# Graph layer: edge aggregation, gated update, attention, and routed expert MLP

A Trainium2 kernel in Tile, and a series of changes to it. Each change is traced through the code, then its result is given.

The kernel normalizes 3125 node rows in 25 tiles of 126, stores them in `xn_dram`, and splits them into `hi` and `lo` for the aggregation matmuls. The generator `find` sorts out the edges of each group of destination nodes and fills `rowT` and `keyT`, from which `build` makes one-hot factors and blocks of the adjacency matrix, in two alternating buffers. After the aggregation and a guarded path for edges that did not fit, the nodes pass through the gated update and attention. Routing then places rows in `xs_dram`, and expert blocks of 256 rows add their results into `acc_dram`. Dependency tracking on tiles places the semaphores, while `tc.issue_after` adds ordering on single engines.

## The inputs

The reference program's inputs, by name, type and shape:

~~~text
x: float32 [3125, 256]
src: int32 [103125]
dst: int32 [103125]
L0_gnn_W_rel: float32 [256, 512]
L0_gnn_b_rel: float32 [512]
L0_gnn_W_root: float32 [256, 512]
L0_gnn_W_ih: float32 [2048, 512]
L0_gnn_W_hh: float32 [2048, 512]
L0_gnn_b_ih: float32 [2048]
L0_gnn_b_hh: float32 [2048]
L0_gnn_W_fc: float32 [512, 256]
L0_gnn_b_fc: float32 [256]
L0_mix_kln_weight: float32 [8, 1, 32]
L0_mix_kln_bias: float32 [8, 1, 32]
L0_mix_vln_weight: float32 [8, 1, 32]
L0_mix_vln_bias: float32 [8, 1, 32]
L0_ffn_Wr: float32 [256, 8]
L0_ffn_br: float32 [8]
L0_ffn_ln_g: float32 [8, 256]
L0_ffn_ln_b: float32 [8, 256]
L0_ffn_W1: float32 [8, 256, 1024]
L0_ffn_b1: float32 [8, 1024]
L0_ffn_W2: float32 [8, 1024, 256]
L0_ffn_b2: float32 [8, 256]
~~~

## The kernel

This version passes the check below. Parts that the changes do not touch are left out, as marked.

~~~python
from contextlib import ExitStack
import concourse.bass as bass
import concourse.tile as tile
from concourse import mybir
from concourse.bass import ds
from concourse.masks import make_identity
from concourse._compat import with_exitstack
F32 = mybir.dt.float32
I32 = mybir.dt.int32
BF16 = mybir.dt.bfloat16
F32R = mybir.dt.float32r
AF = mybir.ActivationFunctionType
OP = mybir.AluOpType
AX = mybir.AxisListType
N = 3125
C = 256
P = 126
T = 25
LAST = N - (T - 1) * P
NP = T * P
TQ = 4
KC = C // 128
HEADS = 8
HC = C // HEADS
DH = 512
KH = DH // 128
NE = 8
HID = 1024
KF = HID // 128
LN_EPS = 1e-5
MIX_EPS = 1e-5
D = 6
NG = NP // D
GQ = 5
GP = NG // GQ
SB = 256
NX = N // SB + 1
NBLK = 2 * N // SB + NE
SURE = 2 * N // SB + NE // 2
R = -(-N // SB) * SB
ROW = C + NE + 1
XROWS = NE * R + SB
KS = 2 * KC + KF
G = 8
GE = 256
GH = GE // 128
DT = D * T
BANK = 3
AC = 252
NB = AC // (BANK * D)
TB = 5
FAR = 1 << 20
MAGIC = 12582912.0
NONE = 3e38
@with_exitstack
def gps_layer(
    ctx: ExitStack,
    tc: tile.TileContext,
    n_edges: int,
    x, src, dst,
    W_rel, b_rel, W_root, W_ihT, b_ih, b_hh, W_fc, b_fc,
    kln_w, kln_b, vln_w, vln_b,
    Wr, br, ln_g, ln_b, W1, b1, W2, b2,
    out,
):
    nc = tc.nc
    NCP = src.shape[1]
    ROWS = -(-(NP + 128) // 128) * 128
    const = ctx.enter_context(tc.tile_pool(name="const", bufs=1))
    main = ctx.enter_context(tc.tile_pool(name="main", bufs=1))
    gw = ctx.enter_context(tc.tile_pool(name="gw", bufs=1))
    stat = ctx.enter_context(tc.tile_pool(name="stat", bufs=4))
    psum = ctx.enter_context(tc.tile_pool(name="psum", bufs=1, space=bass.MemoryType.PSUM))
    dram = ctx.enter_context(tc.tile_pool(name="dram", bufs=1, space=bass.MemoryType.DRAM))
    def ps_tr():
        return psum.tile([128, 512], F32, tag="tr", name="ps_tr", bufs=2)
    def ps_mm():
        return psum.tile([128, 512], F32, tag="mm", name="ps_mm", bufs=3)
    def ps_o():
        return psum.tile([128, 512], F32, tag="o", name="ps_o", bufs=3)
    def rows_of(vec, n, parts):
        return bass.AP(tensor=vec.tensor, offset=vec.offset, ap=[[0, parts], [1, n]])
    xn_dram = dram.tile([NP, C], F32, name="xn_dram")
    xT_dram = dram.tile([128, KC, NP], F32, name="xT_dram")
    root_dram = dram.tile([128, KH, NP], F32, name="root_dram")
    agg_dram = dram.tile([ROWS, C], F32, name="agg_dram")
    xs_dram = dram.tile([XROWS, ROW], F32, name="xs_dram")
    acc_dram = dram.tile([N + 128, C], F32, name="acc_dram")
    ends_dram = dram.tile([NCP + GH, 128, 2], F32, name="ends_dram")
    def tiles_of(ap, t0, t1):
        return ap[t0 * P:t1 * P, :].rearrange("(t p) c -> p t c", p=P)
    def load_nodes(to, t0, t1):
        if t1 == T:
            nc.vector.memset(to[:, T - 1 - t0, :], 0.0)
            nc.sync.dma_start(to[:LAST, T - 1 - t0, :], x[(T - 1) * P:N, :])
            t1 = T - 1
        if t1 > t0:
            nc.sync.dma_start(to[:, :t1 - t0, :], tiles_of(x, t0, t1))
    aggT = main.tile([128, KC, NP], F32, name="aggT")
    edges = ExitStack()
    ep = edges.enter_context(tc.tile_pool(name="edges", bufs=1))
    rowT = ep.tile([128, NG, GH], BF16, name="rowT")
    keyT = ep.tile([128, NG, GH], BF16, name="keyT")
    hi = ep.tile([P, T, C], F32R, name="hi")
    lo = ep.tile([P, T, C], F32R, name="lo")
    two = ep.tile([128, 1, DT, GH], BF16, name="two")
    jp = edges.enter_context(tc.tile_pool(name="adj", bufs=2))
    A0 = jp.tile([P, T, AC], F32R, name="A0", bufs=1)
    nodes = ExitStack()
    np_ = nodes.enter_context(tc.tile_pool(name="nodes", bufs=1))
    xn = np_.tile([P, T, C], F32, name="xn")
    found = ExitStack()
    sp = found.enter_context(tc.tile_pool(name="find", bufs=1, side="right"))
    raw = sp.tile([128, 2, NCP], I32, name="raw")
    firsts = sp.tile([GP, NCP], I32, name="firsts")
    behind = sp.tile([128, NCP], I32, name="behind")
    nc.vector.memset(behind[96:, :], FAR)
    wroot = gw.tile([128, KC, DH], F32, name="wroot")
    def columns_of(ap, k, name):
        of = gw.tile([128, k], F32, name=name)
        nc.sync.dma_start(of, ap)
        return of
    for b in range(T // TB):
        load_nodes(xn[:, b * TB:(b + 1) * TB, :], b * TB, (b + 1) * TB)
        if b == 0:
            nc.sync.dma_start(raw[:, 0, :], dst)
            nc.sync.dma_start(raw[:, 1, :], src)
            nc.sync.dma_start(wroot, W_root.rearrange("(k p) m -> p k m", p=128))
            nc.sync.dma_start(firsts, dst[0:1, :].to_broadcast([GP, NCP]))
            brel = columns_of(b_rel, KH, "brel")
    nc.sync.dma_start(behind[:112, :], dst[1:113, :])
    nc.sync.dma_start(behind[111:127, :], dst[112:, :])
    nc.sync.dma_start(behind[127:, :NCP - 1], dst[0:1, 1:])
    ident = const.tile([128, 128], F32, name="ident")
    make_identity(nc, ident)
    cols = const.tile([128, 128], F32, name="cols")
    nc.gpsimd.iota(cols, pattern=[[1, 128]], base=0, channel_multiplier=0,
                   allow_small_or_imprecise_dtypes=True)
    part = const.tile([128, 1], F32, name="part")
    nc.gpsimd.iota(part, pattern=[[0, 1]], base=0, channel_multiplier=1,
                   allow_small_or_imprecise_dtypes=True)
    limit = sp.tile([GP, GQ], F32, name="limit")
    nc.gpsimd.iota(limit, pattern=[[D * GP, GQ]], base=0, channel_multiplier=D,
                   allow_small_or_imprecise_dtypes=True)
    ones = const.tile([128, 128], F32, name="ones")
    nc.vector.memset(ones, 1.0)
    eps = const.tile([128, 1], F32, name="eps")
    nc.vector.memset(eps, LN_EPS)
    two_f = sp.tile([128, DT], F32, name="two_f")
    nc.gpsimd.iota(two_f, pattern=[[1, DT]], base=0, channel_multiplier=0,
                   allow_small_or_imprecise_dtypes=True)
    def moments(srcs):
        n = len(srcs)
        mv = stat.tile([P, TB, 2], F32, name="mv")
        for i, ap in enumerate(srcs):
            st = stat.tile([P, 6], F32, name="bn")
            nc.vector.bn_stats(st, ap)
            nc.vector.bn_aggr(mv[:, i, :], st)
        rs = stat.tile([P, TB], F32, name="rs")
        nc.scalar.activation(rs[:, :n], mv[:, :n, 1], AF.Sqrt, bias=eps[:P])
        nc.vector.reciprocal(rs[:, :n], rs[:, :n])
        return mv, rs
    def layernorm(dst_ap, src_ap):
        mv, rs = moments([src_ap])
        nc.vector.tensor_scalar(dst_ap, src_ap, mv[:, 0, 0:1], rs[:, 0:1],
                                op0=OP.subtract, op1=OP.mult)
    def transposed(dst_ap, srcs):
        pt = ps_tr()
        for i, s in enumerate(srcs):
            nc.tensor.transpose(pt[:, i * P:(i + 1) * P], s, ident[:P, :P])
        nc.vector.tensor_copy(dst_ap, pt[:, :len(srcs) * P])
    kvbd = const.tile([128, KC, 128], F32, name="kvbd")
    wcol = gw.tile([128, 2, KC], F32, name="wcol")
    for i, ap in enumerate((kln_w, kln_b)):
        nc.sync.dma_start(wcol[:, i, :], ap.rearrange("(k p) -> p k", p=128))
    wrow = gw.tile([128, 2, KC, 128], F32, name="wrow")
    for i, ap in enumerate((vln_w, vln_b)):
        nc.sync.dma_start(wrow[:, i].rearrange("p k c -> p (k c)"), rows_of(ap, C, 128))
    bfc = gw.tile([P, 1, C], F32, name="bfc")
    nc.sync.dma_start(bfc[:, 0, :], rows_of(b_fc, C, P))
    bg = columns_of(b_ih, 4 * KH, "bg").rearrange("p (g k) -> p g k", g=4)
    bg2 = columns_of(b_hh, 4 * KH, "bg2").rearrange("p (g k) -> p g k", g=4)
    wr = gw.tile([128, KC, NE], F32, name="wr")
    nc.sync.dma_start(wr, Wr.rearrange("(k p) e -> p k e", p=128))
    brb = gw.tile([P, 1, NE], F32, name="brb")
    nc.sync.dma_start(brb[:, 0, :], rows_of(br, NE, P))
    small = gw.tile([128, KS, NE], F32, name="small")
    ofs = [columns_of(ap, NE * k, f"of{k}{i}")
           for i, (ap, k) in enumerate(((ln_g, KC), (ln_b, KC), (b1, KF)))]
    total_i = const.tile([128, 1], I32, name="total_i")
    def find():
        rows = sp.tile([128, NCP // 128 + 1, 128, 2], F32, name="rows", tag="both")
        nr = -(-NCP // 128)
        nf, left = NCP // 128, NCP % 128
        nc.gpsimd.memset(rows[:, nf, :, 0], float(FAR))
        nc.gpsimd.memset(rows[:, nf, :, 1], 0.0)
        for i in range(2):
            ends = sp.tile([128, NCP], F32, name="ends", tag="ends", bufs=2)
            nc.scalar.copy(ends, raw[:, i, :])
            for r in range(0, nr, 4):
                pt = ps_tr()
                m = min(4, nr - r)
                for j in range(m):
                    w = min(128, NCP - 128 * (r + j))
                    nc.tensor.transpose(pt[:w, 128 * j:128 * j + 128],
                                        ends[:, 128 * (r + j):128 * (r + j) + w], ident)
                whole_ = m if NCP >= 128 * (r + m) else m - 1
                if whole_:
                    nc.scalar.copy(rows[:, r:r + whole_, :, i],
                                   pt[:, :whole_ * 128].rearrange("p (r e) -> p r e", e=128))
                if whole_ < m:
                    nc.scalar.copy(rows[:left, r + whole_, :, i],
                                   pt[:left, whole_ * 128:m * 128])
        nc.scalar.dma_start(ends_dram[:nf * 128, :, :].rearrange("(r p) e o -> p r e o", p=128),
                            rows[:, :nf, :, :])
        nc.scalar.dma_start(ends_dram[nf * 128:, :, :], rows[:left + GH, nf, :, :])
        below = sp.tile([GP, GQ], F32, name="below")
        scr = sp.tile([GP, NCP], F32, name="scr", tag="ends", bufs=2)
        for q in range(GQ):
            nc.vector.tensor_scalar(scr, firsts, limit[:, q:q + 1], None, op0=OP.is_lt, op1=OP.add,
                                    accum_out=below[:, q:q + 1])
        at = sp.tile([GP, GQ], F32, name="at")
        nc.vector.tensor_scalar(at, below, -1.0, 0.0, op0=OP.add, op1=OP.max)
        at_i = sp.tile([GP, GQ], I32, name="at_i")
        pins.append(nc.vector.tensor_copy(at_i, at))
        near = sp.tile([GP, GQ, 128, 2], F32, name="near", tag="near")
        for q in range(GQ):
            nc.gpsimd.indirect_dma_start(
                out=near[:, q].rearrange("p e o -> p (e o)"), out_offset=None,
                in_=ends_dram.rearrange("n e o -> n (e o)"),
                in_offset=bass.IndirectOffsetOnAxis(ap=at_i[:, q:q + 1], axis=0))
        yield
        for q in range(GQ):
            nc.vector.tensor_scalar(scr[:, :128], near[:, q, :, 0], limit[:, q:q + 1], None,
                                    op0=OP.is_lt, op1=OP.add, accum_out=below[:, q:q + 1])
        begin_i = sp.tile([GP, GQ], I32, name="begin_i")
        nc.vector.scalar_tensor_tensor(begin_i, at, 128.0, below, op0=OP.mult, op1=OP.add)
        both = sp.tile([GP, GQ, GE, 2], F32, name="both", tag="both")
# ... lines 239 to 245 left out
        st_ = sp.tile([GP, GQ, GE], F32, name="st_", tag="near")
        full = sp.tile([128, GQ], F32, name="full")
# ... lines 248 to 260 left out
        wrong = const.tile([128, 2], F32, name="wrong")
        order = sp.tile([128, NCP], F32, name="order", tag="ends", bufs=2)
# ... lines 263 to 267 left out
        total_f = const.tile([128, 1], F32, name="total_f")
        nc.vector.tensor_reduce(total_f, pw[:, :2], AX.X, OP.add)
        off = const.tile([128, 1], F32, name="off")
        nc.vector.tensor_scalar(off, total_f, 1.0, float(FAR), op0=OP.min, op1=OP.mult)
        nc.vector.tensor_copy(total_i, total_f)
        for q in range(GQ):
            pt = ps_tr()
            for o, of in enumerate((g_src, key)):
                for h in range(GH):
                    nc.tensor.transpose(pt[:, (o * GH + h) * GP:(o * GH + h + 1) * GP],
                                        of[:, q, h * 128:h * 128 + 128], ident[:GP, :GP])
            nc.scalar.copy(rowT[:, q * GP:(q + 1) * GP, :],
                           pt[:, :GH * GP].rearrange("p (h g) -> p g h", h=GH))
            nc.vector.tensor_scalar(keyT[:, q * GP:(q + 1) * GP, :],
                                    pt[:, GH * GP:2 * GH * GP].rearrange("p (h g) -> p g h", h=GH),
                                    off, None, op0=OP.add)
    def norm(b):
        s = slice(TB * b, TB * b + TB)
        mv, rs = moments([xn[:, t, :] for t in range(s.start, s.stop)])
        for i, t in enumerate(range(s.start, s.stop)):
            normed = nc.vector.tensor_scalar(xn[:, t, :], xn[:, t, :], mv[:, i, 0:1], rs[:, i:i + 1],
                                             op0=OP.subtract, op1=OP.mult)
        nc.scalar.copy(hi[:, s, :], xn[:, s, :])
        nc.sync.dma_start(tiles_of(xn_dram, s.start, s.stop), xn[:, s, :])
        return normed
    def root(t0):
        ts = range(t0, min(T, t0 + TQ))
        n = len(ts) * P
        xt = np_.tile([128, KC, TQ * P], F32, name="xt", bufs=2)
        for k in range(KC):
            pt = ps_tr()
            for i, t in enumerate(ts):
                nc.tensor.transpose(pt[:, i * P:(i + 1) * P], xn[:, t, 128 * k:128 * k + 128],
                                    ident[:P, :P])
            nc.scalar.copy(xt[:, k, :n], pt[:, :n])
        nc.sync.dma_start(xT_dram[:, :, t0 * P:t0 * P + n], xt[:, :, :n])
        for m in range(KH):
            pm = ps_mm()
            for k in range(KC):
                nc.tensor.matmul(pm[:, :n], wroot[:, k, 128 * m:128 * m + 128], xt[:, k, :n],
                                 start=(k == 0), stop=(k == KC - 1))
            hr = np_.tile([128, TQ * P], F32, name="hr", bufs=6)
            nc.scalar.activation(hr[:, :n], pm[:, :n], AF.Identity, bias=brel[:, m:m + 1])
            nc.sync.dma_start(root_dram[:, m, t0 * P:t0 * P + n], hr[:, :n])
    def build(A, g, c0, m):
        hr = jp.tile([128, BANK, P, GH], BF16, name="hr")
        hk = jp.tile([128, BANK, DT, GH], BF16, name="hk")
        for to, of, w in ((hr, rowT, P), (hk, keyT, DT)):
            row = nc.vector.tensor_tensor(
                to[:, :m], two[:, :, :w, :].to_broadcast([128, m, w, GH]),
                of[:, g:g + m, None, :].to_broadcast([128, m, w, GH]), OP.is_equal)
        pa = ps_mm()
        for i in range(m):
            for h in range(GH):
                mm = nc.tensor.matmul(pa[:P, i * DT:(i + 1) * DT], hr[:, i, :, h], hk[:, i, :, h],
                                      start=(h == 0), stop=(h == GH - 1))
        copy = nc.scalar.copy(A[:, :, c0:c0 + m * D],
                              pa[:P, :m * DT].rearrange("p (d t) -> p t d", t=T))
        return mm, row, copy
    cuts = [*range(0, NP, AC), NP]
    chunks = list(zip(cuts, cuts[1:]))
    def builds(A, c):
        d0, d1 = chunks[c]
        for d in range(d0, d1, BANK * D):
            yield build(A, d // D, d - d0, min(BANK, (d1 - d) // D))
    pins = []
    steps = find()
    with tc.issue_after(norm(0).ins):
        next(steps)
    root(0)
    with tc.issue_after(pins.pop().ins):
        norm(1)
    next(steps)
    nc.vector.tensor_copy(two[:, 0], two_f[:, :, None].to_broadcast([128, DT, GH]))
    root(TQ)
    norm(2)
    root(2 * TQ)
    for _ in steps:
        pass
    norm(3)
    root(3 * TQ)
    norm(4)
    found.close()
    for b in range(T // TB):
        u = slice(b * TB, b * TB + TB)
        nc.vector.tensor_tensor(lo[:, u, :], xn[:, u, :], hi[:, u, :], OP.subtract)
    parts = builds(A0, 0)
    for t0 in range(4 * TQ, T, TQ):
        root(t0)
        for _ in range(5):
            next(parts, None)
    nodes.close()
    gl = ctx.enter_context(tc.tile_pool(name="gl", bufs=1, side="right"))
    wrel = gl.tile([128, KC, DH], F32, name="wrel")
    nc.sync.dma_start(wrel, W_rel.rearrange("(k p) m -> p k m", p=128))
    wih = gl.tile([128, KH, 3, DH], F32, name="wih")
# ... lines 364 to 366 left out
    wfc = gl.tile([128, KH, C], F32, name="wfc")
    nc.sync.dma_start(wfc, W_fc.rearrange("(k p) m -> p k m", p=128))
    keep = ctx.enter_context(tc.tile_pool(name="keep", bufs=1, side="right"))
# ... lines 370 to 375 left out
    tri = keep.tile([P, P], BF16, name="tri")
    nc.gpsimd.tensor_scalar(tri, cols[:P, :P], part[:P], None, op0=OP.is_gt)
    onesb = keep.tile([P, 128], BF16, name="onesb")
    nc.gpsimd.memset(onesb, 1.0)
    first = keep.tile([128, 1, NE], F32, name="first")
    nc.gpsimd.tensor_scalar(first[:, 0, :], cols[:, :NE], float(R), None, op0=OP.mult)
    token = keep.tile([P, T], I32, name="token")
    nc.gpsimd.iota(token, pattern=[[P, T]], base=0, channel_multiplier=1)
    valid = keep.tile([P, 1], F32, name="valid")
    nc.gpsimd.tensor_scalar(valid, part[:P], float(LAST), None, op0=OP.is_lt)
    seen = keep.tile([P, NE], BF16, name="seen")
    nc.gpsimd.memset(seen, 0.0)
    heads = keep.tile([128, 128], F32, name="heads")
    nc.gpsimd.memset(heads, 0.0)
    for i in range(128 // HC):
        nc.gpsimd.memset(heads[i * HC:(i + 1) * HC, i * HC:(i + 1) * HC], 1.0 / N)
    blank = keep.tile([128, ROW], F32, name="blank")
    nc.gpsimd.memset(blank, 0.0)
    nc.gpsimd.iota(blank[:, C + NE:].bitcast(I32), pattern=[[0, 1]], base=N, channel_multiplier=1)
    xs_b = xs_dram.rearrange("(n p) c -> p n c", p=128)
    nb = XROWS // 128
    FILL = 53
    mix = ExitStack()
    mp = mix.enter_context(tc.tile_pool(name="mix", bufs=2, side="right"))
    pkv = []
    nh = TB * HEADS
    MS = -(-nh // NB)
    batches = {}
    def halves(v):
        return [v.rearrange("p (t k h) c -> p t k h c", t=TB, k=KC)[:, :, h] for h in range(KC)]
    def fetch(b):
        q = mp.tile([P, nh, HC], F32, name="q")
        nc.sync.dma_start(q.rearrange("p (t h) c -> p t (h c)", t=TB),
                          tiles_of(xn_dram, TB * b, TB * b + TB))
        batches[b] = (q,)
    def means(b):
        q, = batches[b]
        mean = stat.tile([P, nh], F32, name="hmean", bufs=2)
        nc.vector.tensor_reduce(mean, q, AX.X, OP.add)
        nc.vector.tensor_scalar(mean, mean, -1.0 / HC, None, op0=OP.mult)
        batches[b] += (mean,)
    def differences(b, i):
        q, mean = batches[b]
        for j in range(MS * i, min(nh, MS * i + MS)):
            nc.scalar.activation(q[:, j, :], q[:, j, :], AF.Identity, bias=mean[:, j:j + 1])
    def squares(b, h):
        if h == 0:
            dn = mp.tile([P, TB, KC, 132], F32, name="dn", bufs=1)
            nc.gpsimd.memset(dn[:, :, :, 128:], 1.0)
            std = stat.tile([P, nh, 1], F32, name="hstd", bufs=2)
            batches[b] += (dn, [dn[:, :, h, :128].rearrange("p t (h c) -> p t h c", c=HC)
                                for h in range(KC)], std)
        nc.scalar.activation(batches[b][3][h], halves(batches[b][0])[h], AF.Square)
    def sums(b, h):
        nc.vector.tensor_reduce(halves(batches[b][4])[h][:, :, :, 0], batches[b][3][h],
                                AX.X, OP.add)
    def deviations(b):
        std = batches[b][4]
        nc.scalar.activation(std, std, AF.Sqrt, scale=1.0 / (HC - 1))
    def scales(b):
        std = batches[b][4]
        nc.vector.tensor_scalar(std, std, MIX_EPS, None, op0=OP.add)
        nc.vector.reciprocal(std, std)
    def normed(b, h):
        q, _, _, parts, std = batches[b]
        nc.vector.tensor_tensor(parts[h], halves(q)[h],
                                halves(std)[h].to_broadcast([P, TB, HEADS // KC, HC]), OP.mult)
    def products(b):
        if not pkv:
            pkv.extend(ps_tr() for _ in range(KC))
        dn = batches.pop(b)[2]
        for i in range(TB):
            t = TB * b + i
            n = P if t < T - 1 else LAST
            for h in range(KC):
                nc.tensor.matmul(pkv[h][:, :132], dn[:n, i, h, :128], dn[:n, i, h, :],
                                 start=(t == 0), stop=(t == T - 1))
    def mixed():
        for h in range(KC):
            S = mp.tile([128, 132], F32, name="S")
# ... lines 456 to 460 left out
            kn = mp.tile([128, 128], F32, name="kn")
            nc.vector.tensor_scalar(kn, S[:, :128], kw, None, op0=OP.mult)
            nc.vector.scalar_tensor_tensor(kn, pt[:, :128], kb, kn, op0=OP.mult, op1=OP.add)
            k1 = mp.tile([128, 1], F32, name="k1")
# ... lines 465 to 470 left out
    def inputs(t0):
        n = min(TQ, T - t0) * P
        xT = inp.tile([128, KC, TQ * P], F32, name="xT")
        nc.sync.dma_start(xT[:, :, :n], xT_dram[:, :, t0 * P:t0 * P + n])
        root = inp.tile([128, KH, TQ * P], F32, name="root", bufs=1)
        nc.sync.dma_start(root[:, :, :n], root_dram[:, :, t0 * P:t0 * P + n])
        return xT, root
# ... lines 478 to 486 left out
    with tc.tile_pool(name="odd", bufs=1) as op_:
        As = [A0, op_.tile([P, T, AC], F32R, name="A1")]
        for c, (d0, d1) in enumerate(chunks):
            n = d1 - d0
            A = As[c % 2]
            parts = builds(As[(c + 1) % 2], c + 1) if c + 1 < len(chunks) else iter(())
            pg = [ps_o() for _ in range(KC)]
            def bank(i):
                built = next(parts, None)
                if built is None:
                    return
                with ExitStack() as queued:
                    for ins in built:
                        queued.enter_context(tc.issue_after(ins.ins))
                    for step, *of in queue.pop((c, i), ()):
                        step(*of)
            i = 0
            for t in range(T):
                for k in range(KC):
                    for of in (hi, lo):
                        last = nc.tensor.matmul(pg[k][:, :n], of[:, t, 128 * k:128 * k + 128],
                                                A[:, t, :n], start=(t == 0 and of is hi),
                                                stop=(t == T - 1 and of is lo))
                while i < min(NB, t * NB // (T - 3)):
                    bank(i)
                    i += 1
            for k in range(KC):
                nc.scalar.copy(aggT[:, k, d0:d1], pg[k][:, :n])
            if c == 2 * nb_ + 1:
                mixed()
                mix.close()
                inp = ctx.enter_context(tc.tile_pool(name="inp", bufs=2, side="right"))
                ready = inputs(0)
            i = FILL * c // 2
            if c % 2 == 0 and i < nb:
                w = min(FILL, nb - i)
                fill = nc.sync.dma_start(xs_b[:, i:i + w, :],
                                         blank[:, None, :].to_broadcast([128, w, ROW]))
                tc.add_manual_dep(fill.ins, last.ins.name, mybir.DependencyInfo(
                    mybir.DependencyClass.Sync, mybir.DependencyReason.DATA), reason="later")
    assert not queue
    edges.close()
    total = nc.values_load(total_i[0:1, 0:1], min_val=0, max_val=128 * NCP + NG)
    with tc.If(total > 0):
        with tc.tile_pool(name="any", bufs=1) as ap_:
            zero = ap_.tile([128, C], F32, name="zero")
# ... lines 533 to 535 left out
            before = ap_.tile([128, 128], F32, name="before")
            nc.vector.tensor_scalar(before, cols, part, None, op0=OP.is_lt)
            spare = ap_.tile([128, 1], F32, name="spare")
            nc.vector.tensor_scalar(spare, part, float(NP), None, op0=OP.add)
            with tc.For_i(0, NCP, 1) as g:
                ge = ap_.tile([128, 2], I32, name="ge")
                nc.sync.dma_start(ge[:, 0:1], src[:, ds(g, 1)])
                nc.sync.dma_start(ge[:, 1:2], dst[:, ds(g, 1)])
                gd = ap_.tile([128, 1], F32, name="gd")
                nc.vector.tensor_copy(gd, ge[:, 1:2])
                real = ap_.tile([128, 1], F32, name="real")
                nc.vector.tensor_scalar(real, gd, float(N), None, op0=OP.is_lt)
                xg = ap_.tile([128, C], F32, name="xg")
# ... lines 549 to 553 left out
                same = ap_.tile([128, 128], F32, name="same")
# ... lines 555 to 557 left out
                sums = ap_.tile([128, C], F32, name="sums")
                nc.scalar.copy(sums, po[:, :C])
                scr2 = ap_.tile([128, 128], F32, name="scr2")
                rank = ap_.tile([128, 1], F32, name="rank")
                nc.vector.scalar_tensor_tensor(scr2, same, 1.0, before, op0=OP.mult,
                                               op1=OP.mult, accum_out=rank)
                lead = ap_.tile([128, 1], F32, name="lead")
                nc.vector.scalar_tensor_tensor(lead, rank, 0.0, real, op0=OP.is_equal, op1=OP.mult)
                to = ap_.tile([128, 1], F32, name="to")
                nc.vector.tensor_tensor(to, gd, spare, OP.subtract)
                nc.vector.tensor_tensor(to, to, lead, OP.mult)
                to_i = ap_.tile([128, 1], I32, name="to_i")
# ... lines 570 to 573 left out
            for t0 in range(0, T, TQ):
                ts = range(t0, min(T, t0 + TQ))
                ag = ap_.tile([P, TQ, C], F32, name="ag")
# ... lines 577 to 584 left out
    ew = ctx.enter_context(tc.tile_pool(name="ew", bufs=3, side="right"))
    with tc.tile_pool(name="gnn", bufs=1) as hp, tc.tile_pool(name="rt", bufs=2) as rp:
        CT = TQ * P
        def chunk(t0):
# ... lines 589 to 592 left out
            base = rp.tile([P, TQ, C], F32, name="base")
# ... lines 594 to 597 left out
            hT = hp.tile([128, KH, CT], F32, name="hT")
# ... lines 599 to 606 left out
            hl = hp.tile([128, KH, CT], F32, name="hl")
            for m in range(KH):
                act = hp.tile([128, 3, CT], F32, name="act", bufs=2)
# ... lines 610 to 620 left out
            xl = rp.tile([P, TQ, C], F32, name="xl")
            rows = rp.tile([P, TQ, ROW], F32, name="rows")
# ... lines 623 to 635 left out
            lT = rp.tile([128, KC, CT], F32, name="lT", bufs=1)
# ... lines 637 to 645 left out
            def wide(name):
                return rp.tile([P, TQ, NE], F32, name=name)[:, :nt, :]
            def row(name):
                return rp.tile([P, TQ], F32, name=name)[:, :nt]
            def over(r):
                return r[:, :, None].to_broadcast(shape)
# ... lines 652 to 680 left out
            chosen = rp.tile([P, TQ, NE], BF16, name="chosen")[:, :nt, :]
# ... lines 682 to 690 left out
            prior = rp.tile([P, TQ, NE], BF16, name="prior")
# ... lines 692 to 702 left out
            for r in range(2):
                mine = wide(f"mine{r}")
                nc.vector.tensor_tensor(mine, slot, hits[r], OP.mult)
                at = rp.tile([P, TQ], F32, name=f"at{r}")
                nc.vector.tensor_reduce(at[:, :nt], mine, AX.X, OP.add)
                at_i = rp.tile([P, TQ], I32, name=f"at_i{r}")
# ... lines 709 to 719 left out
    ND = NBLK - NE
    with tc.tile_pool(name="plan", bufs=1) as lp:
        steps = lp.tile([128, 1, NX - 1], F32, name="steps")
        nc.vector.tensor_scalar(steps[:, 0, :], cols[:, :NX - 1], 1.0, float(SB),
                                op0=OP.add, op1=OP.mult)
        upto = lp.tile([128, NE, NE], F32, name="upto")
# ... lines 726 to 729 left out
        held = lp.tile([128, NE], F32, name="held")
        nc.vector.tensor_copy(held, pc)
        full = lp.tile([128, NE, NX - 1], F32, name="full")
        nc.vector.tensor_tensor(full, held[:, :, None].to_broadcast([128, NE, NX - 1]),
                                steps.to_broadcast([128, NE, NX - 1]), OP.is_gt)
        more = lp.tile([128, 1, NE], F32, name="more")
        nc.vector.tensor_reduce(more[:, 0, :], full, AX.X, OP.add)
        nc.vector.tensor_tensor(upto, upto, more.to_broadcast([128, NE, NE]), OP.mult)
        ends = lp.tile([128, 1, NE], F32, name="ends")
        nc.vector.tensor_reduce(ends[:, 0, :], upto, AX.X, OP.add)
        past = lp.tile([128, ND, NE], F32, name="past")
        nc.vector.tensor_tensor(past, cols[:, :ND, None].to_broadcast([128, ND, NE]),
                                ends.to_broadcast([128, ND, NE]), OP.is_ge)
        who = lp.tile([128, ND, 1], F32, name="who")
        nc.vector.tensor_reduce(who[:, :, 0], past, AX.X, OP.add)
        nc.vector.tensor_tensor(past, past, more.to_broadcast([128, ND, NE]), OP.mult)
        gone = lp.tile([128, ND], F32, name="gone")
        nc.vector.tensor_reduce(gone, past, AX.X, OP.add)
        nc.vector.tensor_tensor(gone, cols[:, :ND], gone, OP.subtract)
        nc.vector.tensor_scalar(gone, gone, 1.0, float(SB), op0=OP.add, op1=OP.mult)
        nc.vector.scalar_tensor_tensor(gone, who[:, :, 0], float(R), gone, op0=OP.mult, op1=OP.add)
        nc.vector.tensor_scalar(gone, gone, float(NE * R), None, op0=OP.min)
        begin_i = keep.tile([128, ND], I32, name="begin_i")
        nc.vector.tensor_copy(begin_i, gone)
        is_who = keep.tile([128, ND, NE], F32, name="is_who")
        nc.vector.tensor_tensor(is_who, who.to_broadcast([128, ND, NE]),
                                cols[:, None, :NE].to_broadcast([128, ND, NE]), OP.is_equal)
        nc.vector.tensor_scalar(gone, who[:, :, 0], float(NE - 1), None, op0=OP.min)
        who_i = keep.tile([128, ND], I32, name="who_i")
        nc.vector.tensor_copy(who_i, gone)
        used_i = keep.tile([128, 1], I32, name="used_i")
        nc.vector.tensor_copy(used_i, ends[:, 0, NE - 1:])
    SP = (mybir.EngineType.SP,)
    NH = SB // 128
    with tc.tile_pool(name="ffn", bufs=2) as fp:
        def block(b):
            if b < NE:
                begin, e = b * R, b
                xs_b, w1_b, w2_b = xs_dram[begin:begin + SB, :], W1[e], W2[e]
                b2_b = b2[e:e + 1, :]
            else:
                j = b - NE
                begin = nc.values_load(begin_i[0:1, j:j + 1], engines=SP, min_val=0, max_val=NE * R)
                e = nc.values_load(who_i[0:1, j:j + 1], engines=SP, min_val=0, max_val=NE - 1)
                xs_b = xs_dram[ds(begin, SB), :]
                w1_b, w2_b = (w[ds(e, 1), :, :].rearrange("o r m -> (o r) m") for w in (W1, W2))
                b2_b = b2[ds(e, 1), :]
            w1 = ew.tile([128, KC, HID], F32, name="w1")
            w2 = ew.tile([128, KF, C], F32, name="w2")
            nc.sync.dma_start(w1, w1_b.rearrange("(k p) m -> p k m", p=128))
            nc.sync.dma_start(w2, w2_b.rearrange("(k p) m -> p k m", p=128))
            b2s = ew.tile([128, C], F32, name="b2s")
# ... lines 782 to 784 left out
            else:
                all_ = fp.tile([128, KS, NE], F32, name="all_")
                nc.vector.tensor_tensor(all_, small,
                                        is_who[:, j:j + 1, :].to_broadcast([128, KS, NE]), OP.mult)
                sm = fp.tile([128, KS], F32, name="sm")
                nc.vector.tensor_reduce(sm, all_, AX.X, OP.add)
            lng, lnb, b1s = sm[:, :KC], sm[:, KC:2 * KC], sm[:, 2 * KC:]
            xs = fp.tile([128, NH, ROW], F32, name="xs", bufs=3)
            nc.sync.dma_start(xs, xs_b.rearrange("(h p) c -> p h c", p=128))
            pt = ps_tr()
            for k in range(KC):
                for h in range(NH):
                    nc.tensor.transpose(pt[:, k * SB + h * 128:k * SB + h * 128 + 128],
                                        xs[:, h, 128 * k:128 * k + 128], ident)
            xe = fp.tile([128, KC, SB], F32, name="xe")
            for k in range(KC):
                nc.vector.tensor_scalar(xe[:, k, :], pt[:, k * SB:(k + 1) * SB],
                                        lng[:, k:k + 1], lnb[:, k:k + 1], op0=OP.mult, op1=OP.add)
            hf = fp.tile([128, KF, SB], F32, name="hf")
            for m in range(KF):
                pm = ps_mm()[:, :SB]
                for k in range(KC):
                    nc.tensor.matmul(pm, w1[:, k, 128 * m:128 * m + 128], xe[:, k, :],
                                     start=(k == 0), stop=(k == KC - 1))
                nc.scalar.activation(hf[:, m, :], pm, AF.Gelu, bias=b1s[:, m:m + 1])
            for h in range(NH):
                if b < NE:
                    gate = xs[:, h, C + e:C + e + 1]
                else:
                    gate = fp.tile([128, 1], F32, name="gate", bufs=4)
                    scr = fp.tile([128, NE], F32, name="scr", bufs=4)
                    nc.vector.scalar_tensor_tensor(scr, xs[:, h, C:C + NE], 1.0, is_who[:, j, :],
                                                   op0=OP.mult, op1=OP.mult, accum_out=gate)
                po = ps_o()[:, :C]
                for m in range(KF):
                    nc.tensor.matmul(po, hf[:, m, 128 * h:128 * h + 128], w2[:, m, :],
                                     start=(m == 0), stop=(m == KF - 1))
                y = fp.tile([128, C], F32, name="y", bufs=4)
                nc.vector.tensor_tensor(y, po, b2s, OP.add)
                nc.vector.tensor_scalar(y, y, gate, None, op0=OP.mult)
                nc.gpsimd.indirect_dma_start(
                    out=acc_dram[:, :],
                    out_offset=bass.IndirectOffsetOnAxis(ap=xs[:, h, C + NE:].bitcast(I32), axis=0),
                    in_=y, in_offset=None, compute_op=OP.add)
        for b in range(SURE):
            block(b)
        used = nc.values_load(used_i[0:1, 0:1], min_val=0, max_val=ND)
        for b0, b1 in ((SURE, SURE + 1), (SURE + 1, NBLK)):
            with tc.If(used > b0 - NE):
                for b in range(b0, b1):
                    block(b)
    nc.sync.dma_start(out, acc_dram[:N, :])
def kernel(**inputs):
    import numpy as _np
    import concourse.bacc as _bacc
    import concourse.tile as _tile
    from concourse import mybir as _mybir
    from concourse.bass_utils import run_bass_kernel_spmd as _run
    a = {k: _np.asarray(v) for k, v in inputs.items()}
    n_edges = a["src"].shape[0]
    n_pad = -n_edges % (128 * G)
    def edges(v, fill):
        return _np.concatenate([v, _np.full(n_pad, fill, v.dtype)]).reshape(-1, 128).T
    def columns(v):
        return v.reshape(-1, 128).T
# ... lines 850 to 876 left out
    for name, v in ordered.items():
        v = _np.ascontiguousarray(v)
        arrays[f"in_{name}_dram"] = v
        args.append(nc.dram_tensor(f"in_{name}_dram", v.shape, _mybir.dt.from_np(v.dtype),
                                   kind="ExternalInput").ap())
    args.append(nc.dram_tensor("out_0_dram", a["x"].shape, F32, kind="ExternalOutput").ap())
# ... lines 883 to 887 left out
~~~

## The check

Each version is built for the chip and then run in the instruction-level simulator with its race detector on. The run must end, and the outputs must be finite and agree with the reference within bounds. A version can fail by a data race (a PSUM bank conflict among them), a semaphore race, a deadlock, NaN or inf, wrong values, a read of memory that it has not written, or a refusal by the build. The simulator fills memory that was never written with NaN and refuses most reads of bytes that still belong to an earlier tile. Tile gives a tile its slot at its first write; tiles of one tag take their slots in the order in which the code first writes them, while other ready work may be reordered; a deadlock over slots is found when the kernel is built.

## Change 1, to the kernel above

~~~diff
--- before.py
+++ after.py
@@ -42,6 +42,7 @@
 XROWS = NE * R + SB
 KS = 2 * KC + KF
 G = 8
+NH = SB // 128
 GE = 256
 GH = GE // 128
 DT = D * T
@@ -389,12 +390,6 @@
     nc.gpsimd.memset(heads, 0.0)
     for i in range(128 // HC):
         nc.gpsimd.memset(heads[i * HC:(i + 1) * HC, i * HC:(i + 1) * HC], 1.0 / N)
-    blank = keep.tile([128, ROW], F32, name="blank")
-    nc.gpsimd.memset(blank, 0.0)
-    nc.gpsimd.iota(blank[:, C + NE:].bitcast(I32), pattern=[[0, 1]], base=N, channel_multiplier=1)
-    xs_b = xs_dram.rearrange("(n p) c -> p n c", p=128)
-    nb = XROWS // 128
-    FILL = 53
     mix = ExitStack()
     mp = mix.enter_context(tc.tile_pool(name="mix", bufs=2, side="right"))
     pkv = []
@@ -504,9 +499,9 @@
             for t in range(T):
                 for k in range(KC):
                     for of in (hi, lo):
-                        last = nc.tensor.matmul(pg[k][:, :n], of[:, t, 128 * k:128 * k + 128],
-                                                A[:, t, :n], start=(t == 0 and of is hi),
-                                                stop=(t == T - 1 and of is lo))
+                        nc.tensor.matmul(pg[k][:, :n], of[:, t, 128 * k:128 * k + 128],
+                                         A[:, t, :n], start=(t == 0 and of is hi),
+                                         stop=(t == T - 1 and of is lo))
                 while i < min(NB, t * NB // (T - 3)):
                     bank(i)
                     i += 1
@@ -517,13 +512,6 @@
                 mix.close()
                 inp = ctx.enter_context(tc.tile_pool(name="inp", bufs=2, side="right"))
                 ready = inputs(0)
-            i = FILL * c // 2
-            if c % 2 == 0 and i < nb:
-                w = min(FILL, nb - i)
-                fill = nc.sync.dma_start(xs_b[:, i:i + w, :],
-                                         blank[:, None, :].to_broadcast([128, w, ROW]))
-                tc.add_manual_dep(fill.ins, last.ins.name, mybir.DependencyInfo(
-                    mybir.DependencyClass.Sync, mybir.DependencyReason.DATA), reason="later")
     assert not queue
     edges.close()
     total = nc.values_load(total_i[0:1, 0:1], min_val=0, max_val=128 * NCP + NG)
@@ -746,8 +734,9 @@
         gone = lp.tile([128, ND], F32, name="gone")
         nc.vector.tensor_reduce(gone, past, AX.X, OP.add)
         nc.vector.tensor_tensor(gone, cols[:, :ND], gone, OP.subtract)
-        nc.vector.tensor_scalar(gone, gone, 1.0, float(SB), op0=OP.add, op1=OP.mult)
-        nc.vector.scalar_tensor_tensor(gone, who[:, :, 0], float(R), gone, op0=OP.mult, op1=OP.add)
+        rank = lp.tile([128, ND], F32, name="rank")
+        nc.vector.tensor_scalar(rank, gone, 1.0, float(SB), op0=OP.add, op1=OP.mult)
+        nc.vector.scalar_tensor_tensor(gone, who[:, :, 0], float(R), rank, op0=OP.mult, op1=OP.add)
         nc.vector.tensor_scalar(gone, gone, float(NE * R), None, op0=OP.min)
         begin_i = keep.tile([128, ND], I32, name="begin_i")
         nc.vector.tensor_copy(begin_i, gone)
@@ -757,10 +746,24 @@
         nc.vector.tensor_scalar(gone, who[:, :, 0], float(NE - 1), None, op0=OP.min)
         who_i = keep.tile([128, ND], I32, name="who_i")
         nc.vector.tensor_copy(who_i, gone)
+        left = lp.tile([128, NBLK, 1], F32, name="left")
+        nc.vector.tensor_copy(left[:, :NE, 0], held)
+        nc.vector.tensor_tensor(past, is_who, held[:, None, :].to_broadcast([128, ND, NE]), OP.mult)
+        nc.vector.tensor_reduce(left[:, NE:, 0], past, AX.X, OP.add)
+        nc.vector.tensor_tensor(left[:, NE:, 0], left[:, NE:, 0], rank, OP.subtract)
+        lanes = lp.tile([128, 1, NH], F32, name="lanes")
+        for h in range(NH):
+            nc.vector.tensor_scalar(lanes[:, :, h], part, 128.0 * h, None, op0=OP.add)
+        real = keep.tile([128, NBLK, NH], F32, name="real")
+        nc.vector.tensor_tensor(real, lanes.to_broadcast([128, NBLK, NH]),
+                                left.to_broadcast([128, NBLK, NH]), OP.is_lt)
+        spare = keep.tile([128, NBLK, NH], F32, name="spare")
+        nc.vector.tensor_scalar(spare, real, -1.0, 1.0, op0=OP.mult, op1=OP.add)
+        nc.vector.tensor_scalar(left[:, 0, :], part, float(N), None, op0=OP.add)
+        nc.vector.tensor_scalar(spare, spare, left[:, 0, :], None, op0=OP.mult)
         used_i = keep.tile([128, 1], I32, name="used_i")
         nc.vector.tensor_copy(used_i, ends[:, 0, NE - 1:])
     SP = (mybir.EngineType.SP,)
-    NH = SB // 128
     with tc.tile_pool(name="ffn", bufs=2) as fp:
         def block(b):
             if b < NE:
@@ -807,6 +810,11 @@
                     nc.tensor.matmul(pm, w1[:, k, 128 * m:128 * m + 128], xe[:, k, :],
                                      start=(k == 0), stop=(k == KC - 1))
                 nc.scalar.activation(hf[:, m, :], pm, AF.Gelu, bias=b1s[:, m:m + 1])
+            to = fp.tile([128, NH], I32, name="to", bufs=4)
+            for h in range(NH):
+                nc.vector.tensor_scalar(to[:, h:h + 1], xs[:, h, C + NE:].bitcast(I32),
+                                        real[:, b, h:h + 1], spare[:, b, h:h + 1],
+                                        op0=OP.mult, op1=OP.add)
             for h in range(NH):
                 if b < NE:
                     gate = xs[:, h, C + e:C + e + 1]
@@ -824,7 +832,7 @@
                 nc.vector.tensor_scalar(y, y, gate, None, op0=OP.mult)
                 nc.gpsimd.indirect_dma_start(
                     out=acc_dram[:, :],
-                    out_offset=bass.IndirectOffsetOnAxis(ap=xs[:, h, C + NE:].bitcast(I32), axis=0),
+                    out_offset=bass.IndirectOffsetOnAxis(ap=to[:, h:h + 1], axis=0),
                     in_=y, in_offset=None, compute_op=OP.add)
         for b in range(SURE):
             block(b)
~~~

The change drops the advance fill of `xs_dram` from `blank` and instead computes, per block and row, `real` and `spare`, from which `block` derives the scatter offsets `to`. Two things are to be checked: whether `xs_dram` rows that no token wrote stay without effect on the valid rows of `out`, and whether `to` gives each real row its token and every other row a spare row of `acc_dram`.

`block` loads 256 whole rows of 265 words with `nc.sync.dma_start(xs, xs_b.rearrange("(h p) c -> p h c", p=128))`. The printed writer of rows without a token was the broadcast of `blank`, and it is gone. Two choices for each of 3125 nodes give 6250 routed rows, and 6250 = 24 · 256 + 106, so some expert's count is no multiple of 256. The block with that expert's last rows reads past them, into the rows for which the diff computes `real` as 0. There the simulator's NaN stands, and this load reads it from `xs_dram`.

The offsets are right. Where `lanes` lies below `left`, `to` is the token times 1 plus 0. Elsewhere the int32 view of any bits is a finite number, so times 0 plus `N + p` it names one of rows 3125 to 3252 of `acc_dram`, which `out` does not copy.

That steers only the address. The transposes, `xe`, `hf` and `y` still take all 256 rows as data, and the version already breaks on the NaN in the rows that this load reads from `xs_dram`.

Verdict: it produces NaN or inf.

Result: the version produced NaN or inf.

~~~text
NonfiniteError: xs_dram_76 has 48230 nan elements, 71.09375%
~~~

## Change 2, to the kernel above

~~~diff
--- before.py
+++ after.py
@@ -120,11 +120,11 @@
         of = gw.tile([128, k], F32, name=name)
         nc.sync.dma_start(of, ap)
         return of
+    nc.sync.dma_start(raw[:, 0, :], dst)
+    nc.sync.dma_start(raw[:, 1, :], src)
     for b in range(T // TB):
         load_nodes(xn[:, b * TB:(b + 1) * TB, :], b * TB, (b + 1) * TB)
         if b == 0:
-            nc.sync.dma_start(raw[:, 0, :], dst)
-            nc.sync.dma_start(raw[:, 1, :], src)
             nc.sync.dma_start(wroot, W_root.rearrange("(k p) m -> p k m", p=128))
             nc.sync.dma_start(firsts, dst[0:1, :].to_broadcast([GP, NCP]))
             brel = columns_of(b_rel, KH, "brel")
@@ -213,7 +213,8 @@
                                    pt[:left, whole_ * 128:m * 128])
         nc.scalar.dma_start(ends_dram[:nf * 128, :, :].rearrange("(r p) e o -> p r e o", p=128),
                             rows[:, :nf, :, :])
-        nc.scalar.dma_start(ends_dram[nf * 128:, :, :], rows[:left + GH, nf, :, :])
+        pins.append(nc.scalar.dma_start(ends_dram[nf * 128:, :, :], rows[:left + GH, nf, :, :]))
+        yield
         below = sp.tile([GP, GQ], F32, name="below")
         scr = sp.tile([GP, NCP], F32, name="scr", tag="ends", bufs=2)
         for q in range(GQ):
@@ -287,9 +288,11 @@
         for i, t in enumerate(range(s.start, s.stop)):
             normed = nc.vector.tensor_scalar(xn[:, t, :], xn[:, t, :], mv[:, i, 0:1], rs[:, i:i + 1],
                                              op0=OP.subtract, op1=OP.mult)
-        nc.scalar.copy(hi[:, s, :], xn[:, s, :])
         nc.sync.dma_start(tiles_of(xn_dram, s.start, s.stop), xn[:, s, :])
         return normed
+    def rounded(b):
+        s = slice(TB * b, TB * b + TB)
+        nc.scalar.copy(hi[:, s, :], xn[:, s, :])
     def root(t0):
         ts = range(t0, min(T, t0 + TQ))
         n = len(ts) * P
@@ -332,26 +335,36 @@
             yield build(A, d // D, d - d0, min(BANK, (d1 - d) // D))
     pins = []
     steps = find()
-    with tc.issue_after(norm(0).ins):
+    next(steps)
+    with tc.issue_after(pins.pop().ins):
+        normed = norm(0)
+    with tc.issue_after(normed.ins):
         next(steps)
     root(0)
+    rounded(0)
     with tc.issue_after(pins.pop().ins):
         norm(1)
     next(steps)
     nc.vector.tensor_copy(two[:, 0], two_f[:, :, None].to_broadcast([128, DT, GH]))
     root(TQ)
+    rounded(1)
     norm(2)
     root(2 * TQ)
+    rounded(2)
     for _ in steps:
         pass
     norm(3)
+    rounded(3)
+    norm(4)
+    rounded(4)
+    found.close()
+    parts = builds(A0, 0)
     root(3 * TQ)
-    norm(4)
-    found.close()
+    for _ in range(2):
+        next(parts)
     for b in range(T // TB):
         u = slice(b * TB, b * TB + TB)
         nc.vector.tensor_tensor(lo[:, u, :], xn[:, u, :], hi[:, u, :], OP.subtract)
-    parts = builds(A0, 0)
     for t0 in range(4 * TQ, T, TQ):
         root(t0)
         for _ in range(5):
~~~

The change loads `raw` first, splits `find` with a further `yield`, moves the copies into `hi` to a new function `rounded`, and starts `builds(A0, 0)` earlier. Two things are to be checked: whether each `next(steps)` and `pins.pop()` meets its intended stage and instruction without a cyclic ordering, and whether `hi`, `rowT`, `keyT` and `two` are completely written before their first readers.

`find` now yields after the store into `ends_dram` and again after the gathers. One bare `next(steps)` is added in front, so every later call ends at the same `yield` as before. After the first call `pins` holds only the store, which the first `pins.pop()` hands to `norm(0)`; the second call appends the copy into `at_i`, which the next pop hands to `norm(1)`. `issue_after` binds only instructions on the named one's engine. The chain is `raw`, `ends`, transposes, `rows`, store, the Scalar `Sqrt` of `norm(0)`, `normed`, the Vector work up to `at_i`, `norm(1)`. No link leads back.

`rounded(0)` to `rounded(4)` write five tiles each, 25 = `T`, all before the subtraction into `lo`. `two` is copied whole before `root(TQ)`. `for _ in steps: pass` completes `rowT` and `keyT`, 5 · 105 = 525 = `NG`, before `parts` is advanced. Chunk 0 has 252 columns, hence 14 builds of 18, and 2 + 3 · 5 calls cover them. Dependency tracking puts each of these reads behind its writes.

Verdict: it passes the check.

Result: the version passed the check.

## Change 3, on top of change 2

~~~diff
--- before.py
+++ after.py
@@ -170,6 +170,11 @@
             nc.tensor.transpose(pt[:, i * P:(i + 1) * P], s, ident[:P, :P])
         nc.vector.tensor_copy(dst_ap, pt[:, :len(srcs) * P])
     kvbd = const.tile([128, KC, 128], F32, name="kvbd")
+    def columns_of(ap, k, name):
+        of = gw.tile([128, k], F32, name=name)
+        nc.sync.dma_start(of, ap)
+        return of
+    brel = columns_of(b_rel, KH, "brel")
     wcol = gw.tile([128, 2, KC], F32, name="wcol")
     for i, ap in enumerate((kln_w, kln_b)):
         nc.sync.dma_start(wcol[:, i, :], ap.rearrange("(k p) -> p k", p=128))
@@ -196,7 +201,7 @@
         nc.gpsimd.memset(rows[:, nf, :, 1], 0.0)
         for i in range(2):
             ends = sp.tile([128, NCP], F32, name="ends", tag="ends", bufs=2)
-            nc.scalar.copy(ends, raw[:, i, :])
+            nc.vector.tensor_copy(ends, raw[:, i, :])
             for r in range(0, nr, 4):
                 pt = ps_tr()
                 m = min(4, nr - r)
~~~

The change defines `columns_of` again, loads `b_rel` into a second `brel` tile, and moves the copy of `raw` into `ends` from the Scalar to the Vector engine. Two things are to be checked: whether the two `brel` tiles can take the one slot of their tag in `gw` in turn, and whether the `ends` copy on the Vector engine keeps its values and its place before the transposes.

Both `brel` tiles carry the name `brel` in `gw`, whose `bufs` is 1. The first is written by its load in the node loop. `root` looks `brel` up when it is called, and every call stands after the second `brel = columns_of(b_rel, KH, "brel")`, so no instruction reads the first tile. Its only accessor is its own load, which waits for nothing in `root`. When that load has landed the slot is free, the second load takes it, and `bias=brel[:, m:m + 1]` reads the second tile behind its write. The slot passes on without a circle.

`nc.vector.tensor_copy(ends, raw[:, i, :])` writes the same F32 tile from the same integers. The Trainium skill, page "VectorE: DVE Perf Modes", gives fp32 as the internal format with integers exact below 2^24, and node numbers are below 3125; padding entries passed through fp32 on the Scalar engine as well. The transposes read `ends` and therefore wait for the copy. The copy itself waits only for `raw`: it stands outside every `issue_after` block, and `norm(0)` is bound behind the store on the Scalar engine alone. Nothing in front of the copy depends on the store, so the order stays open-ended.

Verdict: it passes the check.

Result: the version passed the check.

## Change 4, on top of change 2

This one passes the check and is taken as given; a later change starts from it.

~~~diff
--- before.py
+++ after.py
@@ -125,6 +125,8 @@
     for b in range(T // TB):
         load_nodes(xn[:, b * TB:(b + 1) * TB, :], b * TB, (b + 1) * TB)
         if b == 0:
+            nc.sync.dma_start(raw[:, 0, :], dst)
+            nc.sync.dma_start(raw[:, 1, :], src)
             nc.sync.dma_start(wroot, W_root.rearrange("(k p) m -> p k m", p=128))
             nc.sync.dma_start(firsts, dst[0:1, :].to_broadcast([GP, NCP]))
             brel = columns_of(b_rel, KH, "brel")
~~~

## Change 5, on top of change 4

~~~diff
--- before.py
+++ after.py
@@ -120,8 +120,6 @@
         of = gw.tile([128, k], F32, name=name)
         nc.sync.dma_start(of, ap)
         return of
-    nc.sync.dma_start(raw[:, 0, :], dst)
-    nc.sync.dma_start(raw[:, 1, :], src)
     for b in range(T // TB):
         load_nodes(xn[:, b * TB:(b + 1) * TB, :], b * TB, (b + 1) * TB)
         if b == 0:
~~~

The change removes the loads of `raw` in front of the node loop and leaves those issued in its first pass. Two things are to be checked: whether both halves of `raw` are still written before `find` copies them into `ends`, and whether `norm(0)`, held behind the `ends_dram` store taken from `pins`, can proceed with `raw` loaded after the first nodes of `xn`.

In the pass `b == 0` stand `nc.sync.dma_start(raw[:, 0, :], dst)` and `nc.sync.dma_start(raw[:, 1, :], src)`. Between them they fill both halves of the `[128, 2, NCP]` tile. `find` is a generator, and its first `next(steps)` stands after the whole node loop, so both loads are traced before `nc.scalar.copy(ends, raw[:, i, :])` for `i` = 0 and 1. Each copy reads one half and waits for the load of that half. With the earlier loads gone, each half has exactly one writer, and no read lies in front of it.

The load of the first five tiles of `xn` now precedes those of `raw` on the Sync queue. It writes its own tile and needs nothing from `find`. The `raw` loads need nothing from `xn` either; they lead through `ends`, the transposes and `rows` to the store that `pins.pop()` returns. `tc.issue_after` binds only Scalar instructions of `norm(0)`, which is the `Sqrt` in `moments`. That `Sqrt` follows the store, and the store waits for no part of `norm(0)`, so both can proceed.

Verdict: it passes the check.

Result: the version passed the check.

## Change 6, to the kernel above

~~~diff
--- before.py
+++ after.py
@@ -170,6 +170,11 @@
             nc.tensor.transpose(pt[:, i * P:(i + 1) * P], s, ident[:P, :P])
         nc.vector.tensor_copy(dst_ap, pt[:, :len(srcs) * P])
     kvbd = const.tile([128, KC, 128], F32, name="kvbd")
+    def columns_of(ap, k, name):
+        of = gw.tile([128, k], F32, name=name)
+        nc.sync.dma_start(of, ap)
+        return of
+    brel = columns_of(b_rel, KH, "brel")
     wcol = gw.tile([128, 2, KC], F32, name="wcol")
     for i, ap in enumerate((kln_w, kln_b)):
         nc.sync.dma_start(wcol[:, i, :], ap.rearrange("(k p) -> p k", p=128))
@@ -196,7 +201,7 @@
         nc.gpsimd.memset(rows[:, nf, :, 1], 0.0)
         for i in range(2):
             ends = sp.tile([128, NCP], F32, name="ends", tag="ends", bufs=2)
-            nc.scalar.copy(ends, raw[:, i, :])
+            nc.vector.tensor_copy(ends, raw[:, i, :])
             for r in range(0, nr, 4):
                 pt = ps_tr()
                 m = min(4, nr - r)
@@ -213,7 +218,7 @@
                                    pt[:left, whole_ * 128:m * 128])
         nc.scalar.dma_start(ends_dram[:nf * 128, :, :].rearrange("(r p) e o -> p r e o", p=128),
                             rows[:, :nf, :, :])
-        nc.scalar.dma_start(ends_dram[nf * 128:, :, :], rows[:left + GH, nf, :, :])
+        pins.append(nc.scalar.dma_start(ends_dram[nf * 128:, :, :], rows[:left + GH, nf, :, :]))
         below = sp.tile([GP, GQ], F32, name="below")
         scr = sp.tile([GP, NCP], F32, name="scr", tag="ends", bufs=2)
         for q in range(GQ):
~~~

The change loads `b_rel` into a second `brel` tile, copies `raw` into `ends` on the Vector engine, and appends the last `ends_dram` store to `pins`. Two things are to be checked: whether `pins.pop()` returns an instruction that `norm(1)` can safely follow, and whether both `brel` tiles can use the single slot of their tag in `gw` with `root` reading loaded values.

The first `next(steps)` runs to the `yield` after the gathers. On the way it appends the store into `ends_dram`, then the copy `nc.vector.tensor_copy(at_i, at)`. `pins.pop()` takes the last entry, so `norm(1)` follows the `at_i` copy on the Vector engine, and the store simply stays in the list. That copy depends on `firsts`, `limit` and a slot for `scr`, the third tile of the tag `ends` with 2 slots; the slot frees when the transposes of the first `ends` tile are done. The copies into `ends`, now Vector work inside the `issue_after` block, stand behind the last `tensor_scalar` of `norm(0)`, which needs nothing from `find`. None of this waits for `norm(1)`, so there is no circle.

The two `brel` tiles share one slot in `gw`. `root` is first called after the second assignment, so only the second tile is read. The first tile's sole accessor is its load; once that completes the slot is free, the second load fills it, and dependency tracking holds the `bias=brel[:, m:m + 1]` reads behind that load.

Verdict: it passes the check.

Result: the version passed the check.
